# A change to a kernel

A Trainium2 kernel in Tile. Each change is traced through the code before it is run; then its result is given, and at the end why.

## The inputs

The reference program's inputs, by name, type and shape:

~~~text
L0_attn_x: float32 [8, 512, 256]
L0_attn_ln_w: float32 [256]
L0_attn_ln_b: float32 [256]
L0_attn_Wq: float32 [256, 256]
L0_attn_Wk: float32 [256, 256]
L0_attn_Wv: float32 [256, 512]
L0_attn_Wg: float32 [256, 512]
L0_attn_g_norm_w: float32 [128]
L0_attn_Wo: float32 [512, 256]
L0_ffn_wqkv: float32 [2, 256, 1536]
L0_ffn_q_scale: float32 [2, 64]
L0_ffn_k_scale: float32 [2, 64]
L0_ffn_wo: float32 [2, 512, 256]
L0_ffn_ln_g: float32 [2, 256]
L0_ffn_ln_b: float32 [2, 256]
L0_ffn_w1: float32 [2, 256, 1364]
L0_ffn_b1: float32 [2, 1364]
L0_ffn_w2: float32 [2, 682, 256]
L0_ffn_b2: float32 [2, 256]
L1_attn_W_DQ: float32 [256, 64]
L1_attn_W_UQ: float32 [64, 256]
L1_attn_W_QR: float32 [64, 128]
L1_attn_W_DKV: float32 [256, 64]
L1_attn_W_UK: float32 [64, 256]
L1_attn_W_UV: float32 [64, 256]
L1_attn_W_KR: float32 [256, 8]
L1_attn_W_O: float32 [256, 256]
L1_ffn_gate_w: float32 [256, 8]
L1_ffn_w1: float32 [8, 256, 1024]
L1_ffn_w2: float32 [8, 1024, 256]
~~~

## The kernel

This version passes the check below. Parts that the changes do not touch are left out, as marked.

~~~python
import math
from contextlib import ExitStack
import numpy as np
import concourse.bass as bass
import concourse.tile as tile
from concourse import mybir
F16 = mybir.dt.float16
F32 = mybir.dt.float32
U32, I32 = mybir.dt.uint32, mybir.dt.int32
AF = mybir.ActivationFunctionType
ALU = mybir.AluOpType
AX = mybir.AxisListType
PSUM = bass.MemoryType.PSUM
DRAM = bass.MemoryType.DRAM
P = 128
B, T, D = 8, 512, 256
NB = T // P
EPS = 1e-5
TS = 128
STRIDE = 4096 + TS
NDYN = 63
NT = 4096 // TS
ROW = 258
FREE = 8 * STRIDE
# ... lines 25 to 32 left out
    cos, sin = np.cos(ang), np.sin(ang)
# ... lines 34 to 43 left out
    base = ((half + f32(0.4 * 64)) / f32(1.4 * 64)).astype(f32)
# ... lines 45 to 54 left out
    cos, sin = np.repeat(np.cos(ang), 2, -1), np.repeat(np.sin(ang), 2, -1)
# ... lines 56 to 74 left out
def host_layout(x):
# ... lines 76 to 86 left out
    w1, b1 = f["L0_ffn_w1"], f["L0_ffn_b1"]
    w1p = np.zeros((2, D, 11 * P), np.float32)
    b1p = np.zeros((2, 11 * P), np.float32)
    for dst, src in ((w1p, w1), (b1p, b1)):
# ... lines 91 to 104 left out
    o["x_wu"] = np.concatenate([wu, wu], 0)
    o["x_wo"] = a["W_O"]
    o["e_gate"] = f["L1_ffn_gate_w"]
# ... lines 108 to 138 stand in the diff
    for n, a in {**host_layout(inputs), **host_constants()}.items():
        arrays[f"in_{n}_dram"] = np.ascontiguousarray(a)
        A[n] = nc.dram_tensor(f"in_{n}_dram", a.shape, mybir.dt.from_np(a.dtype), kind="ExternalInput").ap()
# ... lines 142 to 146 left out
def tokens(ap):
    return ap.rearrange("(n p) d -> p n d", p=P)
class Rows:
    def __init__(self, W, tag):
        self.tiles = [W.t([P, 2, D], F32, tag) for i in range(2)]
    def __call__(self, n):
        return self.tiles[n // 2][:, n % 2, :]
# ... lines 154 to 157 left out
        for kk, c0, c1, v in self.parts:
            if kk == k and c0 <= c and c + n <= c1:
                return v[:, i, c - c0 : c - c0 + n]
        raise KeyError((k, c, n))
class Work:
# ... lines 163 to 169 stand in the diff
class Program:
    def __init__(self, nc, tc, ctx, A, out, tap, nb):
        self.nc, self.tc, self.ctx, self.A, self.out, self.tap, self.nb = nc, tc, ctx, A, out, tap, nb
        self.cp = ctx.enter_context(tc.tile_pool(name="const", bufs=1))
        self.drp = ctx.enter_context(tc.tile_pool(name="dram", bufs=1, space=DRAM))
        self.psp = ctx.enter_context(tc.tile_pool(name="ps", space=PSUM))
        self.wk = ctx.enter_context(tc.tile_pool(name="wk"))
        self.n = 0
# ... lines 178 to 183 stand in the diff
        return f"{s}_{self.n}"
    def ps(self, use, dt=F32):
        return self.psp.tile([P, 512 if dt == F32 else 1024], dt, tag=use, name=self.name(use), bufs=PS.get(use))
    def t(self, shape, dt, tag, small=None):
        size = 4 if dt in (F32, U32, I32) else 2
        n = math.prod(shape[1:])
        words = -(-n * size // 4)
        if small or (small is None and words < 256):
            if tag not in self.rings:
                k = RINGS.get(tag, RING)
                self.rings[tag] = [self.small_at, k, 0]
                self.small_at += k * words
                assert self.small_at <= SMALL, tag
            at, k, i = self.rings[tag]
            self.rings[tag][2] += 1
            v = self.small[:, at + (i % k) * words : at + (i % k + 1) * words]
        else:
            v = self.wk.tile([P, -(-words // UNIT) * UNIT], F32, tag=tag, name=self.name(tag), bufs=CAPS.get(tag))[:, :words]
        v = v[: shape[0]]
        if dt != F32:
            v = v.bitcast(dt)[:, :n]
        if len(shape) > 2:
            names = "abcdefg"[: len(shape) - 1]
            v = v.rearrange(f"p ({' '.join(names)}) -> p {' '.join(names)}", **{c: d for c, d in zip(names[1:], shape[2:])})
# ... lines 208 to 227 stand in the diff
            s = at[0]
            if s[2] is None:
                if not jobs:
# ... lines 231 to 249 stand in the diff
            self.nc.tensor.matmul(ps, l, r, start=(k == 0), stop=(k == len(pairs) - 1))
    def mm3(self, ps, terms):
        self.mm(ps, [m for lh, ll, rh, rl in terms for m in ((lh, rh), (lh, rl), (ll, rh))])
    def stack_heads(self, hl, dst, heads, bank, use):
        pt = self.ps(bank, F16)
# ... lines 255 to 260 left out
    def rows_dma(self, rows, dram, store=False):
        for i, v in enumerate(rows.tiles):
            d = dram[:, 2 * i : 2 * i + 2, :]
            if store:
                self.dma(d, v)
            else:
                self.dma(v, d)
    def split_weight(self, w, hi, lo, sc):
        self.nc.scalar.activation(hi, w, AF.Copy if isinstance(sc, float) else AF.Identity, scale=sc)
        self.nc.vector.scalar_tensor_tensor(lo, w, sc, hi, ALU.mult, ALU.subtract)
    def prep(self, src, kc, cuts, tag, scale, each=None):
# ... lines 272 to 274 left out
        for c0, c1 in zip(cuts, cuts[1:]):
# ... lines 276 to 290 left out
    def norm(self, W, parts):
        nc = self.nc
        mv = W.t([P, NB, 2], F32, "mv")
        for n in range(NB):
            xs = parts(n)
# ... lines 296 to 302 left out
        nc.gpsimd.tensor_tensor(r[:, 1, :], mv[:, :, 0], r[:, 0, :], ALU.mult)
        nc.gpsimd.tensor_scalar(r[:, 1, :], r[:, 1, :], -1.0, 0.0, ALU.mult, ALU.add)
# ... lines 305 to 320 stand in the diff
        self.dma(self.ident, A["ident"])
        self.ident16 = self.t([P, P], F16, "ident16", small=True)
# ... lines 323 to 340 left out
    def pin(self, ins):
        return self.tc.keep_in_program_order(ins)
    def load(self, out, in_):
        return self.pin(self.dma(out, in_))
    def retention(self):
# ... lines 346 to 352 stand in the diff
            nc.vector.tensor_scalar(gws, lnwb[:, 4:5], 64.0, None, ALU.mult)
            w["WI"] = self.prep(A["r_w"], 2, (0, 512, 1024, 1536), "r_w", lambda k: 64.0)
            for t in ("cos", "sin"):
                w[t] = []
                for n in range(NB):
                    v = self.t([P, 512], F32, "r_" + t)
                    self.dma(v, A["r_" + t][:, n].rearrange("p h d -> p (h d)"))
                    w[t].append(v)
# ... lines 361 to 373 stand in the diff
        nc.gpsimd.tensor_tensor(r2, r2, mv[:, :, 1], ALU.mult)
        nc.gpsimd.tensor_scalar(r2, r2, 1.0, EPS, ALU.mult, ALU.add)
# ... lines 376 to 383 stand in the diff
        for c in range(2):
            ps = self.ps("r_tf")
# ... lines 386 to 394 stand in the diff
            blk = slice(n * P, (n + 1) * P)
            self.mm3(ps, [(th[:, c, blk], tl[:, c, blk], WI(0, c, c0, 512), WI(1, c, c0, 512)) for c in range(2)])
            return ps
        SH = None
        for c in range(2):
            kst = W.t([P, 2, 4, P], F16, "kst")
            qst = W.t([P, 2, 4, P], F16, "qst")
            qsw = W.t([P, 2, 4, P], F16, "qsw")
            v = [W.t([P, 512], F32, "v") for i in range(2)]
            ks, us = [], []
            for i in range(2):
                n = 2 * c + i
                ps = proj(n, 0)
                a = W.t([P, 512], F32, "ra")
                bb = W.t([P, 512], F32, "rb")
                nc.vector.tensor_tensor(a, ps, cos[n], ALU.mult)
# ... lines 411 to 425 stand in the diff
                nc.scalar.activation(tg, ps, AF.Tanh, scale=1.0 / 128)
                u = W.t([P, 512], F32, "u")
# ... lines 428 to 434 left out
            for h in range(4):
# ... lines 436 to 438 left out
                pt = W.t([P, 384], F32, "p")
# ... lines 440 to 445 left out
            for i in range(2):
                n = 2 * c + i
                po = self.ps("r_o")
                for h in range(4):
# ... lines 450 to 452 left out
                        mms += [(ptl[h][:, 256:384], v[1][:, hs])]
                    if c == 1:
# ... lines 455 to 461 stand in the diff
                nc.gpsimd.tensor_tensor(ss, ss, self.mhalf[:, :4], ALU.pow)
                y = W.t([P, 512], F32, "y")
# ... lines 464 to 466 left out
                yield 1.3
                pt = self.ps("r_yt")
# ... lines 469 to 475 stand in the diff
                yield 1.7
            if c == 0:
                SH = W.t([P, 4, P], F16, "SH")
                psu = self.ps("r_u")
# ... lines 480 to 488 left out
        self.rows_dma(x, self.s_d[b], store=True)
# ... lines 490 to 492 left out
        nc, A = self.nc, self.A
        w["qkv"] = self.prep(A["f_wqkv"][l], 2, (0, 512, 1024, 1536), "qkv", lambda k: 64.0)
        qk = self.t([P, 2, 64], F32, "qks")
        src = A["f_qk"][l]
# ... lines 497 to 519 left out
        b1 = self.t([P, 2, 11], F32, "b1")
# ... lines 521 to 527 left out
        nc, A = self.nc, self.A
        W = Work(self, "f")
# ... lines 530 to 559 left out
        self.rows_dma(x0, self.x1_d[b], store=True)
        if "x1" in self.tap:
            self.rows_dma(x0, tokens(self.tap["x1"][b]), store=True)
    def silu_residual(self, W, y, s, x):
        nc = self.nc
        for yt, st, xt in zip(y.tiles, s.tiles, x.tiles):
# ... lines 566 to 572 stand in the diff
        H = 8
        th = W.t([P, 2, T], F16, "th")
        tl = W.t([P, 2, T], F16, "tl")
        self.features(W, "f_tf", lambda n, c: x(n)[:, c * P : (c + 1) * P], True, th, tl)
        yield 1.0
        kst, v, q = {}, {}, {}
# ... lines 579 to 592 left out
    def att_front(self, W, w, n, th, tl, kst, v, q):
        nc = self.nc
        H = 8
        WI, tab = w["qkv"], w["tab"]
        def proj(c0):
            ps = self.ps("f_pj")
            blk = slice(n * P, (n + 1) * P)
            self.mm3(ps, [(th[:, c, blk], tl[:, c, blk], WI(0, c, c0, 512), WI(1, c, c0, 512)) for c in range(2)])
            return ps
        ss = W.t([P, 2, H], F32, "ss")
        rr = W.t([P, 2, H], F32, "rr")
# ... lines 604 to 610 stand in the diff
            nc.gpsimd.tensor_tensor(rr[:, j, :], ss[:, j, :], self.mhalf[:, :H], ALU.pow)
            a = W.t([P, 512], F32, "ra")
            bb = W.t([P, 512], F32, "rb")
            av = a.rearrange("p (h d) -> p h d", h=H)
            cos = tab[n][:, 2 * j, :].unsqueeze(1).to_broadcast([P, H, 64])
            nc.vector.tensor_tensor(av, ps.rearrange("p (h d) -> p h d", h=H), cos, ALU.mult)
            pv, bv = (z.rearrange("p (h s d) -> p h s d", h=H, s=2) for z in (ps, bb))
# ... lines 618 to 635 stand in the diff
        qst = W.t([P, H, P], F16, "qst")
        qsw = W.t([P, H, P], F16, "qsw")
# ... lines 638 to 641 left out
    def att_back(self, W, w, wmask, n, x, kst, v, q):
        nc = self.nc
        H = 8
        qst, qsw, rr = q[n]
# ... lines 646 to 648 left out
        for hp in range(H // 2):
# ... lines 650 to 668 left out
        po = self.ps("f_av")
        for hp in range(H // 2):
# ... lines 671 to 675 left out
            pf = W.t([P, 2, 2, P], F32, "p")
# ... lines 677 to 682 left out
        on = W.t([P, 512], F32, "on")
        nc.vector.tensor_tensor(on.rearrange("p (h d) -> p h d", h=H), po.rearrange("p (h d) -> p h d", h=H), rs.unsqueeze(2).to_broadcast([P, H, 64]), ALU.mult)
        pt = self.ps("f_ot")
# ... lines 686 to 692 stand in the diff
        yield 5.4
    def mlp(self, W, w, x):
        nc = self.nc
        xs = W.t([P, NB, P], F32, "xs")
        self.pin(nc.gpsimd.memset(xs[0:1, 0, :], 0.0))
        for i, v in enumerate(x.tiles):
            self.dma(xs[1:P, 2 * i : 2 * i + 2, :], v[0 : P - 1, :, P:])
            k = 2 - i
            self.dma(xs[0:1, 2 * i + 1 : 2 * i + 1 + k, :], v[P - 1 : P, 0:k, P:])
        r, _ = self.norm(W, lambda n: [x(n)[:, 0:P], xs[:, n, :]])
# ... lines 703 to 709 stand in the diff
        yield 1.0
        W1, b1 = w["w1"], w["b1"]
        def w1(f):
# ... lines 713 to 753 stand in the diff
    def x_setup(self):
        self.xs_d = self.drp.tile([FREE + TS, ROW], F32, tag="xs_d", name="xs_d")
# ... lines 756 to 768 left out
        nc, A = self.nc, self.A
        W = Work(self, "x")
# ... lines 771 to 790 left out
    def latent_batch(self, W, b, WD, WU, WO, WG, tri, ones, tab, toks):
        nc = self.nc
# ... lines 793 to 807 stand in the diff
        th = W.t([P, 2, T], F16, "th")
        tl = W.t([P, 2, T], F16, "tl")
        self.features(W, "x_tf", lambda n, c: xr[n][:, 0, c * P : (c + 1) * P], False, th, tl)
        yield 1.0
        cs = W.pair(T, "cs")
# ... lines 813 to 823 stand in the diff
            self.mm(psq[:, :384], [(cs[0][:, blk], WU(i, 0, 0, 384)) for i in range(2)])
            self.mm3(psq[:, 384:392], [(th[:, c, blk], tl[:, c, blk], WD(0, c, 256, 8), WD(1, c, 256, 8)) for c in range(2)])
            psk = self.ps("x_pj")
            self.mm(psk, [(cs[1][:, blk], WU(i, 0, 384, 512)) for i in range(2)])
            qhl = W.t([P, H, 2, 24], F16, "qhl")
# ... lines 829 to 836 stand in the diff
            for src, lo, m in ((qv[:, :, 16:24], 0, H), (psq[:, 384:392].unsqueeze(1), H, 1)):
                nc.vector.tensor_tensor(ra[:, lo : lo + m, :], src, C.unsqueeze(1).to_broadcast([P, m, 8]), ALU.mult)
# ... lines 839 to 844 left out
            nc.gpsimd.tensor_scalar(khl[:, :, 0, 16:24], kb, 1.0, 0.0, ALU.mult, ALU.add)
            nc.gpsimd.tensor_tensor(khl[:, :, 1, 16:24], kb, khl[:, :, 0, 16:24], ALU.subtract)
# ... lines 847 to 854 stand in the diff
                et = W.t([96, 8, P], F16, "et")
# ... lines 856 to 893 stand in the diff
            blk = slice(n * P, (n + 1) * P)
            ps = self.ps("x_ot")
# ... lines 896 to 901 left out
            nc.vector.tensor_tensor(o.rearrange("p (h d) -> p h d", h=H), pv[:, :, 0:16], rs.unsqueeze(2).to_broadcast([P, H, 16]), ALU.mult)
            pt = self.ps("x_ot")
# ... lines 904 to 913 stand in the diff
            self.rows_dma(so, tokens(self.tap["s1"][b]), store=True)
    def route(self, W, b, th, tl, WG, tri, ones, toks, xr):
        nc = self.nc
        ps = self.ps("x_g")
        lg = W.t([P, NB, 8], F32, "lg")
        for n in range(NB):
            blk = slice(n * P, (n + 1) * P)
# ... lines 921 to 949 left out
        ps = self.ps("x_g")
# ... lines 951 to 958 left out
        for k in range(2):
# ... lines 960 to 964 left out
            for n in range(NB):
                nc.gpsimd.indirect_dma_start(out=self.xs_d, out_offset=bass.IndirectOffsetOnAxis(ap=pos[:, n : n + 1], axis=0), in_=xr[n][:, k, :], in_offset=None)
# ... lines 967 to 981 stand in the diff
        E = 8
        rows = self.t([P, TS // P], F32, "erow")
# ... lines 984 to 1009 left out
        tl_, ex = self.t([P, NDYN, E], F32, "tl_"), self.t([P, NDYN, E], F32, "ex")
        self.load(tl_, A["e_tile"])
        self.load(ex, A["e_exp"])
        le = self.t([P, NDYN, E], F32, "le")
# ... lines 1014 to 1021 left out
        nc.vector.tensor_reduce(tr, le, AX.X, ALU.add)
        nc.vector.tensor_scalar(tr, tr, float(FREE), None, ALU.add)
        nc.vector.tensor_scalar(te, te, 7.0, None, ALU.min)
# ... lines 1025 to 1032 stand in the diff
            ld = self.dma(xt, src)
            ids = self.t([P, 1], U32, "e_ids")
            nc.vector.tensor_copy(ids, xt[:, 256:257])
            ps = self.ps("e_tf")
            for c in range(2):
# ... lines 1038 to 1044 stand in the diff
                ps = self.ps("e_w1")
                for i in range(4):
                    f = 4 * f4 + i
                    self.mm3(ps[:, i * TS : (i + 1) * TS], [(w1(0, c, f), w1(1, c, f), xv[:, 0, c, :], xv[:, 1, c, :]) for c in range(2)])
# ... lines 1049 to 1077 stand in the diff
            self.rows_dma(s1, self.s1_d[b])
            self.rows_dma(x1, self.x1_d[b])
# ... lines 1080 to 1086 stand in the diff
            self.rows_dma(x1, tokens(self.out[b]), store=True)
def kernel(**inputs):
# ... lines 1089 to 1094 left out
~~~

## The check

Each version is built for the chip and then run in the instruction-level simulator with its race detector on. The run must end, and the outputs must be finite and agree with the reference within bounds. A version can fail by a data race, a semaphore race, a deadlock, NaN or inf, wrong values, a read of memory that it has not written, or a refusal by the build. The simulator fills memory that was never written with NaN and refuses most reads of bytes that still belong to an earlier tile. Tile gives a tile its slot at its first write; tiles of one tag take their slots in the order in which the code first writes them, while other ready work may be reordered; a deadlock over slots is found when the kernel is built. The race detector takes semaphore waits and drains, with what follows from them, as order. Queue order serves between TensorE's matmuls and transposes, except in the row-tile case below; on another engine it does not order a compute instruction's write after an earlier compute instruction's read, whatever the distance. It also counts as data races, when nothing orders them, two engines on one PSUM bank and 32-partition quadrant, reads included; two matmuls from different row tiles of one tiling mode into one bank and quadrant; and two Pool instructions in which different Q7 cores both read or both write the same 16 partitions, the cores being counted from each operand's start partition. A wait on an engine's compute instruction covers its earlier compute instructions. Most reads of SBUF or PSUM bytes last written under another tensor's name are refused, padding included.

## Change 1, to the kernel above

~~~diff
--- before.py
+++ after.py
@@ -108,31 +108,37 @@
     o["e_w1"] = f["L1_ffn_w1"]
     o["e_w2"] = f["L1_ffn_w2"]
     return o
-ENGINES = {"r_kst": "v", "r_qst": "a", "r_p": "av", "f_kst": "v", "f_qst": "a", "f_p": "av", "x_qt": "a", "x_kt": "v"}
-STREAMS = 4
-SPACING = {"r": 18.0, "f": 18.0, "x": 20.0, "w": 0.0}
+ENGINES = {
+    "r_kst": "av", "r_qst": "av", "r_p": "av", "f_kst": "v", "f_qst": "a", "f_p": "av", "x_qt": "v", "x_kt": "aav", "x_cl": "v", "e_hh": "av", "e_c1": "v",
+    "e_c2": "v", "e_y": "a", "e_hl": "v", "e_sum": "v", "r_hl": "v", "f_hl": "v", "f_h16": "p", "r_xn": "p", "r_xr": "p", "r_tf": "a", "r_th": "v", "r_tl": "p",
+    "r_add": "p", "r_hh": "a", "r_v": "a", "r_sq": "a", "r_yh": "a", "f_th": "a", "f_sq": "a", "f_add": "p", "f_rr": "p", "f_hh": "a", "f_v": "a", "f_oh": "a",
+    "f_xl": "p", "f_g": "v", "f_hg": "a", "f_sg": "p", "x_th": "a", "x_xn": "p", "x_ct": "a", "x_qh": "a", "x_kh": "a", "x_vz": "a", "x_pa": "a", "x_oh": "a",
+    "x_so": "a", "e_xh": "a", "e_sg": "p",
+}
+STREAMS = {"r": 4, "f": 4, "x": 3, "w": 4}
+SPACING = {"r": 18.0, "f": 18.0, "x": 15.5, "w": 0.0}
 CAPS = {
-    "r_w": 6, "stg": 3, "r_cos": 4, "r_sin": 4, "r_wo": 2, "qkv": 12, "rawtab": 1, "tab": 4, "wo": 4, "w1": 12, "w2": 6, "f_h5": 3,
-    "x_wd": 2, "x_wu": 2, "x_wo": 1, "x_vz": 6, "e_W1": 1, "e_W2": 1,
-    "x": 8, "th": 4, "tl": 4, "xl": 2, "h": 2, "so": 2, "kst": 6, "qst": 4, "qsw": 4, "v": 7, "ra": 2, "rb": 2, "hl": 5, "p": 3, "sq": 1, "y": 1, "yhl": 1,
-    "r_tg": 1, "r_u": 4, "r_SH": 1,
-    "f_sm": 8, "f_xs": 1, "f_g": 2, "f_fin": 4, "f_gate": 1,
-    "x_xrow": 4, "x_cs": 1, "x_QT": 2, "x_KT": 2, "x_qhl": 1, "x_khl": 1, "x_et": 2, "x_oT": 4, "x_pf": 6,
-    "e_x": 3, "e_c1": 2, "e_c2": 2, "e_xhl": 2, "e_hh": 2, "e_hl": 2, "e_g": 2, "e_y": 2, "e_y1": 2, "e_y2": 2, "e_s1": 2, "e_x1": 2, "e_gate": 2, "tl_": 1, "ex": 1, "le": 1,
+    "stg": 5, "tl_": 1, "ex": 1, "le": 1,
+    "r_w": 6, "r_cos": 4, "r_sin": 4, "r_wo": 2, "r_tg": 1, "r_u": 4, "r_SH": 1,
+    "r_x": 8, "r_xr": 2, "r_th": 4, "r_tl": 4, "r_tf": 2, "r_kst": 6, "r_qst": 4, "r_qsw": 4, "r_v": 7, "r_ra": 2, "r_rb": 2, "r_hl": 5, "r_p": 3, "r_sq": 1, "r_y": 1, "r_yhl": 1,
+    "qkv": 12, "rawtab": 1, "tab": 4, "wo": 4, "w1": 12, "w2": 6, "f_sm": 8, "f_xs": 1, "f_g": 12, "f_fin": 4, "f_gate": 1,
+    "f_x": 8, "f_th": 4, "f_tl": 4, "f_xl": 2, "f_h": 2, "f_kst": 6, "f_qst": 4, "f_qsw": 4, "f_v": 7, "f_ra": 2, "f_rb": 2, "f_hl": 5, "f_p": 3, "f_sq": 1, "f_on": 1, "f_ohl": 1,
+    "x_wd": 2, "x_wu": 2, "x_wo": 1, "x_vz": 8, "x_xrow": 7, "x_cs": 1, "x_QT": 24, "x_KT": 24, "x_qhl": 4, "x_khl": 3, "x_et": 3, "x_oT": 3, "x_pf": 20,
+    "x_x": 8, "x_th": 3, "x_tl": 4, "x_o": 1, "x_ohl": 1, "x_so": 2,
+    "e_W1": 4, "e_W2": 4, "e_x": 3, "e_stg": 4, "e_c1": 2, "e_c2": 2, "e_xhl": 3, "e_hh": 2, "e_hl": 2, "e_g": 2, "e_y": 2, "e_y1": 2, "e_y2": 2, "e_s1": 2, "e_x1": 2, "e_gate": 2,
 }
 PS = {
     "r_tf": 1, "r_pj": 2, "r_tr": 1, "r_sc": 2, "r_o": 1, "r_yt": 1, "r_wo": 1, "r_u": 1,
     "f_b": 1, "f_tf": 1, "f_pj": 1, "f_tr": 1, "f_sc": 1, "f_av": 1, "f_pt": 1, "f_ot": 1, "f_wo": 1, "f_w1": 1, "f_w2": 1,
-    "x_tf": 1, "x_pj": 2, "x_tr": 1, "x_g": 1, "x_sc": 2, "x_av": 1, "x_ot": 1,
-    "e_tf": 1, "e_w1": 2, "e_w2": 2,
+    "x_tf": 2, "x_pj": 2, "x_tr": 1, "x_g": 1, "x_sc": 3, "x_av": 3, "x_ot": 4,
+    "e_tf": 2, "e_w1": 2, "e_w2": 2,
 }
-SHARED = {t: t for t in "x th tl kst qst qsw v ra rb hl p sq y yhl xl h so".split()}
-SHARED |= {"xr": "xl", "tf": "h", "on": "y", "o": "y", "ohl": "yhl"}
 SMALL, RING = 3800, 4
 RINGS = {t: 1 for t in "ident ident16 mhalf iota8 base8 epad run toks lnwb gws x_wg trif ones xtab tri tei wmask gt kts cnt nt end endt off te tr erow".split()}
 RINGS |= {t: 2 for t in "x_rxa x_rxb x_lg x_eq x_oh0 x_oh1 x_row x_o16 qks b1 gb gs".split()}
 RINGS |= {t: 10 for t in "f_ss f_rr f_mx".split()}
 UNIT = 520
+ROOM = 0
 def build(nc, inputs, stages="RFXE", taps=(), nb=B):
     arrays = {}
     A = {}
@@ -163,7 +169,7 @@
     def __init__(self, prog, phase):
         self.prog, self.phase = prog, phase
     def t(self, shape, dt, tag):
-        return self.prog.t(shape, dt, SHARED.get(tag) or f"{self.phase}_{tag}")
+        return self.prog.t(shape, dt, f"{self.phase}_{tag}")
     def pair(self, n, tag):
         v = self.t([P, 2, n], F16, tag)
         return v[:, 0, :], v[:, 1, :]
@@ -178,6 +184,8 @@
         self.turn = {}
         self.small = self.cp.tile([P, SMALL], F32, tag="small", name="small")
         self.small_at = 0
+        if ROOM:
+            self.cp.tile([P, ROOM], F32, tag="room", name="room")
         self.rings = {}
     def name(self, s):
         self.n += 1
@@ -208,20 +216,36 @@
         return v
     def dma(self, out, in_):
         return self.nc.sync.dma_start(out, in_)
-    def copy(self, use, out, in_):
+    def whose(self, use):
         e = ENGINES[use]
         i = self.turn.get(use, 0)
         self.turn[use] = i + 1
-        e = e[i % len(e)]
+        return e[i % len(e)]
+    def engine(self, use):
+        return {"v": self.nc.vector, "p": self.nc.gpsimd, "a": self.nc.scalar}[self.whose(use)]
+    def copy(self, use, out, in_):
+        e = self.whose(use)
         if e == "a":
             self.nc.scalar.copy(out, in_)
         elif e == "v":
             self.nc.vector.tensor_copy(out, in_)
         else:
             self.nc.gpsimd.tensor_scalar(out, in_, 1.0, 0.0, ALU.mult, ALU.add)
+    def affine(self, use, out, in_, scale, bias):
+        e = self.whose(use)
+        if e == "a":
+            self.nc.scalar.activation(out, in_, AF.Identity, bias=bias, scale=scale)
+        else:
+            (self.nc.vector if e == "v" else self.nc.gpsimd).tensor_scalar(out, in_, scale, bias, ALU.mult, ALU.add)
+    def square(self, use, out, in_):
+        if self.whose(use) == "a":
+            self.nc.scalar.activation(out, in_, AF.Square)
+        else:
+            self.nc.vector.tensor_tensor(out, in_, in_, ALU.mult)
     def streams(self, jobs):
         jobs = list(jobs)[::-1]
-        at = [[0.0, i, None] for i in range(STREAMS)]
+        at = [[0.0, i, None, None] for i in range(max(STREAMS.values()))]
+        here = {p: 0 for p in STREAMS}
         last = 0.0
         while at:
             at.sort(key=lambda a: a[:2])
@@ -231,19 +255,24 @@
                     at.pop(0)
                     continue
                 phase, gen = jobs[-1]
+                if here[phase] >= STREAMS[phase]:
+                    s[0] = min(a[0] for a in at if a[2]) + 0.01
+                    continue
                 if s[0] < last + SPACING[phase]:
                     s[0] = last + SPACING[phase]
                     if len(at) > 1 and s[0] > at[1][0]:
                         continue
                 jobs.pop()
                 last = s[0]
-                s[2] = gen()
+                s[2], s[3] = gen(), phase
+                here[phase] += 1
             try:
                 s[0] += next(s[2])
             except StopIteration:
                 s[2] = None
-    def split(self, hi, lo, ps):
-        self.nc.scalar.copy(hi, ps)
+                here[s[3]] -= 1
+    def split(self, use, hi, lo, ps):
+        self.copy(use, hi, ps)
         self.nc.vector.tensor_tensor(lo, ps, hi, ALU.subtract)
     def mm(self, ps, pairs):
         for k, (l, r) in enumerate(pairs):
@@ -305,16 +334,17 @@
         return r, mv
     def features(self, W, bank, src, shift, th, tl):
         nc = self.nc
+        use = bank[:2] + "th"
         for c in range(2):
             ps = self.ps(bank)
             for n in range(NB):
                 nc.tensor.transpose(ps[:, n * P : (n + 1) * P], src(n, c), self.ident)
             if shift and c == 1:
-                self.split(th[:, c, 1:T], tl[:, c, 1:T], ps[:, 0 : T - 1])
+                self.split(use, th[:, c, 1:T], tl[:, c, 1:T], ps[:, 0 : T - 1])
                 self.pin(nc.gpsimd.memset(th[:, c, 0:1], 0.0))
                 self.pin(nc.gpsimd.memset(tl[:, c, 0:1], 0.0))
             else:
-                self.split(th[:, c, :], tl[:, c, :], ps)
+                self.split(use, th[:, c, :], tl[:, c, :], ps)
     def emit(self, stages):
         nc, A, tc = self.nc, self.A, self.tc
         self.ident = self.t([P, P], F32, "ident", small=True)
@@ -346,7 +376,11 @@
         nc, A = self.nc, self.A
         W = Work(self, "r")
         w = {}
+        xs = {}
         def weights():
+            for b in range(min(2, self.nb)):
+                xs[b] = Rows(W, "x")
+                self.rows_dma(xs[b], tokens(A["x"][b]))
             lnwb = w["lnwb"] = self.t([P, 5], F32, "lnwb")
             self.dma(lnwb, A["r_lnwb"])
             gws = self.t([P, 1], F32, "gws")
@@ -361,13 +395,15 @@
             w["WO"] = self.prep(A["r_wo"], 4, (0, 256), "r_wo", lambda k: gws[:, 0:1])
             yield 0.0
         def job(b):
-            return lambda: self.retention_batch(W, b, **w)
+            return lambda: self.retention_batch(W, b, xs, **w)
         return [("w", weights)] + [("r", job(b)) for b in range(self.nb)]
-    def retention_batch(self, W, b, WI, WO, lnwb, cos, sin):
+    def retention_batch(self, W, b, xs, WI, WO, lnwb, cos, sin):
         nc = self.nc
         gam = [1.0 - 2.0 ** (-5 - h) for h in range(4)]
-        x = Rows(W, "x")
-        self.rows_dma(x, tokens(self.A["x"][b]))
+        if b not in xs:
+            xs[b] = Rows(W, "x")
+            self.rows_dma(xs[b], tokens(self.A["x"][b]))
+        x = xs[b]
         r, mv = self.norm(W, lambda n: [x(n)])
         r2 = W.t([P, NB], F32, "r2")
         nc.gpsimd.tensor_tensor(r2, r[:, 0, :], r[:, 0, :], ALU.mult)
@@ -376,8 +412,8 @@
         nc.gpsimd.tensor_tensor(r2, r2, self.mhalf[:, :NB], ALU.pow)
         xr = Rows(W, "xr")
         for n in range(NB):
-            nc.gpsimd.tensor_scalar(x(n), x(n), r[:, 0, n : n + 1], r[:, 1, n : n + 1], ALU.mult, ALU.add)
-            nc.gpsimd.tensor_scalar(xr(n), x(n), r2[:, n : n + 1], 0.0, ALU.mult, ALU.add)
+            self.affine("r_xn", x(n), x(n), r[:, 0, n : n + 1], r[:, 1, n : n + 1])
+            self.affine("r_xr", xr(n), x(n), r2[:, n : n + 1], 0.0)
         self.rows_dma(x, self.xn_d[b], store=True)
         th = W.t([P, 2, T], F16, "th")
         tl = W.t([P, 2, T], F16, "tl")
@@ -386,9 +422,9 @@
             for n in range(NB):
                 nc.tensor.transpose(ps[:, n * P : (n + 1) * P], xr(n)[:, c * P : (c + 1) * P], self.ident)
             tf = W.t([P, T], F32, "tf")
-            nc.scalar.activation(tf, ps, AF.Identity, bias=lnwb[:, 2 + c : 3 + c], scale=lnwb[:, c : c + 1])
-            nc.vector.tensor_copy(th[:, c, :], tf)
-            nc.gpsimd.tensor_tensor(tl[:, c, :], tf, th[:, c, :], ALU.subtract)
+            self.affine("r_tf", tf, ps, lnwb[:, c : c + 1], lnwb[:, 2 + c : 3 + c])
+            self.copy("r_th", th[:, c, :], tf)
+            self.engine("r_tl").tensor_tensor(tl[:, c, :], tf, th[:, c, :], ALU.subtract)
         yield 1.0
         def proj(n, c0):
             ps = self.ps("r_pj")
@@ -411,15 +447,15 @@
                 pv, bv, sv = (z.rearrange("p (h s d) -> p h s d", h=8, s=2) for z in (ps, bb, sin[n]))
                 for s in range(2):
                     nc.vector.tensor_tensor(bv[:, :, s, :], pv[:, :, 1 - s, :], sv[:, :, s, :], ALU.mult)
-                nc.gpsimd.tensor_tensor(a, a, bb, ALU.add)
+                self.engine("r_add").tensor_tensor(a, a, bb, ALU.add)
                 hl = W.t([P, 8, 2, 64], F16, "hl")
                 av = a.rearrange("p (h d) -> p h d", h=8)
-                nc.scalar.copy(hl[:, :, 0, :], av)
-                nc.vector.tensor_tensor(hl[:, :, 1, :], av, hl[:, :, 0, :], ALU.subtract)
+                self.copy("r_hh", hl[:, :, 0, :], av)
+                self.engine("r_hl").tensor_tensor(hl[:, :, 1, :], av, hl[:, :, 0, :], ALU.subtract)
                 ks.append(a)
                 yield 1.3
                 ps = proj(n, 512)
-                nc.scalar.activation(v[i], ps, AF.Copy, scale=1.0 / 64)
+                self.affine("r_v", v[i], ps, 1.0 / 64, 0.0)
                 yield 1.3
                 ps = proj(n, 1024)
                 tg = W.t([P, 512], F32, "tg")
@@ -455,7 +491,7 @@
                         mms += [(q[:, i, h, :], SH[:, h, :]) for q in (qst, qsw)]
                     self.mm(po[:, hs], mms)
                 sq = W.t([P, 512], F32, "sq")
-                nc.scalar.activation(sq, po, AF.Square)
+                self.square("r_sq", sq, po)
                 ss = W.t([P, 4], F32, "ss")
                 nc.vector.tensor_reduce(ss, sq.rearrange("p (h d) -> p h d", h=4), AX.X, ALU.add)
                 nc.gpsimd.tensor_scalar(ss, ss, 256.0 / 128, 256.0 * EPS * 128 * 128, ALU.mult, ALU.add)
@@ -469,7 +505,7 @@
                 for k in range(4):
                     nc.tensor.transpose(pt[:, k * P : (k + 1) * P], y[:, k * P : (k + 1) * P], self.ident)
                 yh, yl = W.pair(512, "yhl")
-                self.split(yh, yl, pt)
+                self.split("r_yh", yh, yl, pt)
                 pw = self.ps("r_wo")
                 self.mm3(pw[:, :256], [(yh[:, k * P : (k + 1) * P], yl[:, k * P : (k + 1) * P], WO(0, k, 0, 256), WO(1, k, 0, 256)) for k in range(4)])
                 nc.vector.scalar_tensor_tensor(x(n), pw[:, :256], 1.0 / 512, x(n), ALU.mult, ALU.add)
@@ -566,7 +602,7 @@
             g = W.t([P, 2, D], F32, "gate")
             nc.scalar.activation(g, yt, AF.Tanh, scale=0.5)
             nc.vector.scalar_tensor_tensor(g, g, 1.0, yt, ALU.add, ALU.mult)
-            nc.gpsimd.tensor_tensor(st, st, g, ALU.mult)
+            self.engine(W.phase + "_sg").tensor_tensor(st, st, g, ALU.mult)
             nc.vector.scalar_tensor_tensor(xt, st, 0.5, xt, ALU.mult, ALU.add)
     def attention(self, W, w, wmask, x):
         nc = self.nc
@@ -604,7 +640,7 @@
         for j in (1, 0):
             ps = proj(512 * j)
             sq = W.t([P, 512], F32, "sq")
-            nc.scalar.activation(sq, ps, AF.Square)
+            self.square("f_sq", sq, ps)
             nc.vector.tensor_reduce(ss[:, j, :], sq.rearrange("p (h d) -> p h d", h=H), AX.X, ALU.add)
             f = (1.0 / 16, 1.0 / 1024)[j]
             nc.vector.tensor_scalar(ss[:, j, :], ss[:, j, :], f, 4096e-24 * f, ALU.mult, ALU.max)
@@ -618,18 +654,18 @@
             for s in range(2):
                 sin = tab[n][:, 2 * j + 1, 32 * s : 32 * s + 32].unsqueeze(1).to_broadcast([P, H, 32])
                 nc.vector.tensor_tensor(bv[:, :, s, :], pv[:, :, 1 - s, :], sin, ALU.mult)
-            nc.gpsimd.tensor_tensor(a, a, bb, ALU.add)
+            self.engine("f_add").tensor_tensor(a, a, bb, ALU.add)
             if j == 1:
-                nc.gpsimd.tensor_tensor(av, av, rr[:, 1, :].unsqueeze(2).to_broadcast([P, H, 64]), ALU.mult)
+                self.engine("f_rr").tensor_tensor(av, av, rr[:, 1, :].unsqueeze(2).to_broadcast([P, H, 64]), ALU.mult)
             hl = W.t([P, H, 2, 64], F16, "hl")
-            nc.scalar.copy(hl[:, :, 0, :], av)
-            nc.vector.tensor_tensor(hl[:, :, 1, :], av, hl[:, :, 0, :], ALU.subtract)
+            self.copy("f_hh", hl[:, :, 0, :], av)
+            self.engine("f_hl").tensor_tensor(hl[:, :, 1, :], av, hl[:, :, 0, :], ALU.subtract)
             yield 1.3
             if j == 1:
                 hlk = hl
                 ps = proj(1024)
                 v[n] = W.t([P, 512], F32, "v")
-                nc.scalar.copy(v[n], ps)
+                self.copy("f_v", v[n], ps)
                 yield 1.3
         kst[n] = W.t([P, H, P], F16, "kst")
         self.stack_heads(hlk, kst[n], H, "f_tr", "f_kst")
@@ -686,7 +722,7 @@
         for k in range(4):
             nc.tensor.transpose(pt[:, k * P : (k + 1) * P], on[:, k * P : (k + 1) * P], self.ident)
         oh, ol = W.pair(512, "ohl")
-        self.split(oh, ol, pt)
+        self.split("f_oh", oh, ol, pt)
         pw = self.ps("f_wo")
         self.mm3(pw[:, :256], [(oh[:, k * P : (k + 1) * P], ol[:, k * P : (k + 1) * P], w["wo"](0, k, 0, 256), w["wo"](1, k, 0, 256)) for k in range(4)])
         nc.vector.scalar_tensor_tensor(x(n), pw[:, :256], 1.0 / 4096, x(n), ALU.mult, ALU.add)
@@ -703,7 +739,7 @@
         xl = Rows(W, "xl")
         for n in range(NB):
             for c, src in enumerate((x(n)[:, 0:P], xs[:, n, :])):
-                nc.gpsimd.tensor_scalar(xl(n)[:, c * P : (c + 1) * P], src, r[:, 0, n : n + 1], r[:, 1, n : n + 1], ALU.mult, ALU.add)
+                self.affine("f_xl", xl(n)[:, c * P : (c + 1) * P], src, r[:, 0, n : n + 1], r[:, 1, n : n + 1])
         th = W.t([P, 2, T], F16, "th")
         tl = W.t([P, 2, T], F16, "tl")
         self.features(W, "f_tf", lambda n, c: xl(n)[:, c * P : (c + 1) * P], False, th, tl)
@@ -713,41 +749,48 @@
             ps = self.ps("f_w1")
             self.mm3(ps, [(W1(0, c, f * P, P), W1(1, c, f * P, P), th[:, c, :], tl[:, c, :]) for c in range(2)])
             return ps
-        g = W.t([P, 6, T], F32, "g")
-        g16 = g.bitcast(F16).rearrange("p f (s t) -> p f s t", s=2)
-        self.pin(nc.gpsimd.memset(g[32:64, 5, :], 0.0))
+        g = [W.t([P, T], F32, "g") for f in range(6)]
+        g16 = [v.bitcast(F16).rearrange("p (s t) -> p s t", s=2) for v in g]
+        self.pin(nc.gpsimd.memset(g[5][32:64], 0.0))
+        self.pin(nc.gpsimd.memset(g16[5][64:65, 0, :], 64.0))
+        self.pin(nc.gpsimd.memset(g16[5][64:65, 1, :], 0.0))
         prem = w1(10)
-        nc.vector.tensor_scalar(g[0:42, 5, :], prem[64:106], 1.0 / 64, b1[64:106, 0, 10:11], ALU.mult, ALU.add)
+        nc.vector.tensor_scalar(g[5][0:42], prem[64:106], 1.0 / 64, b1[64:106, 0, 10:11], ALU.mult, ALU.add)
         arem = W.t([P, T], F32, "h")
         nc.scalar.activation(arem[0:42], prem[0:42], AF.Identity, bias=b1[0:42, 1, 10:11])
         yield 1.3
+        late = []
         for f in range(5):
             ps = w1(5 + f)
-            nc.vector.tensor_scalar(g[:, f, :], ps, 1.0 / 64, b1[:, 0, 5 + f : 6 + f], ALU.mult, ALU.add)
+            e = self.whose("f_g")
+            if e == "g":
+                nc.scalar.activation(g[f], ps, AF.Gelu, bias=b1[:, 0, 5 + f : 6 + f], scale=1.0 / 64)
+            else:
+                late.append(f)
+                if e == "v":
+                    nc.vector.tensor_scalar(g[f], ps, 1.0 / 64, b1[:, 0, 5 + f : 6 + f], ALU.mult, ALU.add)
+                else:
+                    nc.scalar.activation(g[f], ps, AF.Identity, bias=b1[:, 0, 5 + f : 6 + f], scale=1.0 / 64)
             yield 1.3
-        nc.scalar.activation(g[:, 0:5, :], g[:, 0:5, :], AF.Gelu)
-        nc.scalar.activation(g[0:42, 5, :], g[0:42, 5, :], AF.Gelu)
+        for f in late:
+            nc.scalar.activation(g[f], g[f], AF.Gelu)
+        nc.scalar.activation(g[5][0:42], g[5][0:42], AF.Gelu)
         h = W.t([P, T], F32, "h")
-        nc.gpsimd.tensor_tensor(h[0:42], arem[0:42], g[0:42, 5, :], ALU.mult)
-        h5 = W.t([P, 2, T], F16, "h5")
-        self.pin(nc.gpsimd.memset(h5[32:64, :, :], 0.0))
-        self.pin(nc.gpsimd.memset(h5[64:65, 0, :], 64.0))
-        self.pin(nc.gpsimd.memset(h5[64:65, 1, :], 0.0))
-        nc.scalar.copy(h5[0:42, 0, :], h[0:42])
-        nc.vector.tensor_tensor(h5[0:42, 1, :], h[0:42], h5[0:42, 0, :], ALU.subtract)
+        nc.gpsimd.tensor_tensor(h[0:42], arem[0:42], g[5][0:42], ALU.mult)
+        nc.scalar.copy(g16[5][0:42, 0, :], h[0:42])
+        nc.vector.tensor_tensor(g16[5][0:42, 1, :], h[0:42], g16[5][0:42, 0, :], ALU.subtract)
         for f in range(5):
             ps = w1(f)
             h = W.t([P, T], F32, "h")
-            nc.vector.scalar_tensor_tensor(h, ps, b1[:, 1, f : f + 1], g[:, f, :], ALU.add, ALU.mult)
-            nc.scalar.copy(g16[:, f, 0, :], h)
-            nc.gpsimd.tensor_tensor(g16[:, f, 1, :], h, g16[:, f, 0, :], ALU.subtract)
+            nc.vector.scalar_tensor_tensor(h, ps, b1[:, 1, f : f + 1], g[f], ALU.add, ALU.mult)
+            self.copy("f_hg", g16[f][:, 0, :], h)
+            self.engine("f_h16").tensor_tensor(g16[f][:, 1, :], h, g16[f][:, 0, :], ALU.subtract)
             yield 1.3
         W2 = w["w2"]
         for n in range(NB):
             ps = self.ps("f_w2")
             blk = slice(n * P, (n + 1) * P)
-            terms = [(g16[:, k, 0, blk], g16[:, k, 1, blk], W2(0, k, 0, 256), W2(1, k, 0, 256)) for k in range(5)]
-            terms.append((h5[0:65, 0, blk], h5[0:65, 1, blk], W2(0, 5, 0, 256)[0:65], W2(1, 5, 0, 256)[0:65]))
+            terms = [(g16[k][:r, 0, blk], g16[k][:r, 1, blk], W2(0, k, 0, 256)[:r], W2(1, k, 0, 256)[:r]) for k, r in enumerate((P, P, P, P, P, 65))]
             self.mm3(ps[:, :256], terms)
             nc.vector.scalar_tensor_tensor(x(n), ps[:, :256], 1.0 / 4096, x(n), ALU.mult, ALU.add)
             yield 2.0
@@ -793,15 +836,13 @@
         vz = []
         H = 16
         R2 = 1.0 / math.sqrt(24.0)
-        SEG = (768, 384, 128, 0)
-        PW = 1280
         x = Rows(W, "x")
         self.rows_dma(x, self.x1_d[b])
         r, _ = self.norm(W, lambda n: [x(n)])
         xr = [W.t([P, 2, ROW], F32, "xrow") for n in range(NB)]
         for n in range(NB):
             for k in range(2):
-                nc.gpsimd.tensor_scalar(xr[n][:, k, 0:D], x(n), r[:, 0, n : n + 1], r[:, 1, n : n + 1], ALU.mult, ALU.add)
+                self.affine("x_xn", xr[n][:, k, 0:D], x(n), r[:, 0, n : n + 1], r[:, 1, n : n + 1])
         if "xn1" in self.tap:
             for n in range(NB):
                 self.dma(self.tap["xn1"][b, n * P : (n + 1) * P, :], xr[n][:, 0, 0:D])
@@ -813,11 +854,11 @@
         for j, ct in enumerate(cs):
             ps = self.ps("x_pj")
             self.mm3(ps, [(WD(0, c, j * P, P), WD(1, c, j * P, P), th[:, c, :], tl[:, c, :]) for c in range(2)])
-            nc.scalar.copy(ct, ps)
+            self.copy("x_ct", ct, ps)
             nc.vector.tensor_tensor(ct[64:128], ps[64:128], ct[64:128], ALU.subtract)
         yield 2.6
-        QT = [W.t([96, NB, 8, P], F16, "QT") for par in range(2)]
-        KT = [W.t([96, NB, 8, P], F16, "KT") for par in range(2)]
+        QT = [[W.t([96, 8, P], F16, "QT") for n in range(NB)] for par in range(2)]
+        KT = [[W.t([96, 8, P], F16, "KT") for n in range(NB)] for par in range(2)]
         for n in range(NB):
             blk = slice(n * P, (n + 1) * P)
             psq = self.ps("x_pj")
@@ -829,8 +870,8 @@
             khl = W.t([P, H, 2, 24], F16, "khl")
             qv = psq[:, :384].rearrange("p (h d) -> p h d", h=H)
             kv = psk[:, 0:256].rearrange("p (h d) -> p h d", h=H)
-            self.split(qhl[:, :, 0, 0:16], qhl[:, :, 1, 0:16], qv[:, :, 0:16])
-            self.split(khl[:, :, 0, 0:16], khl[:, :, 1, 0:16], kv)
+            self.split("x_qh", qhl[:, :, 0, 0:16], qhl[:, :, 1, 0:16], qv[:, :, 0:16])
+            self.split("x_kh", khl[:, :, 0, 0:16], khl[:, :, 1, 0:16], kv)
             C, S = tab[:, n, 0, :], tab[:, n, 1, :]
             ra = W.t([P, 17, 8], F32, "rxa")
             rb = W.t([P, 17, 8], F32, "rxb")
@@ -847,8 +888,8 @@
             vz.append(W.t([P, H, 32], F32, "vz"))
             self.pin(nc.gpsimd.memset(vz[n][:, :, 16:32], 0.0))
             nc.gpsimd.memset(vz[n][:, :, 16:17], 1.0)
-            nc.scalar.copy(vz[n][:, :, 0:16], psk[:, 256:512].rearrange("p (h d) -> p h d", h=H))
-            for hl, dst, use in ((qhl, QT, "x_qt"), (khl, KT, "x_kt")):
+            self.copy("x_vz", vz[n][:, :, 0:16], psk[:, 256:512].rearrange("p (h d) -> p h d", h=H))
+            for hl, use in ((qhl, "x_qt"), (khl, "x_kt")):
                 pt = self.ps("x_tr", F16)
                 for hp in range(8):
                     nc.tensor.transpose(pt[:96, hp * P : (hp + 1) * P], hl[:, 2 * hp : 2 * hp + 2].rearrange("p h s d -> p (h s d)"), self.ident16)
@@ -856,38 +897,47 @@
                 self.copy(use, et, pt[:96].rearrange("p (h t) -> p h t", h=8))
                 for par in range(2):
                     p0 = 48 * par
-                    self.dma(dst[par][0:48, n], et[p0 : p0 + 48])
                     if hl is qhl:
-                        self.dma(dst[par][48:96, n], et[p0 : p0 + 48])
+                        for d in (0, 48):
+                            self.dma(QT[par][n][d : d + 48], et[p0 : p0 + 48])
                     else:
-                        self.dma(dst[par][48:72, n], et[p0 + 24 : p0 + 48])
-                        self.dma(dst[par][72:96, n], et[p0 : p0 + 24])
+                        kt = KT[par][n]
+                        self.dma(kt[0:48], et[p0 : p0 + 48])
+                        self.dma(kt[48:72], et[p0 + 24 : p0 + 48])
+                        self.dma(kt[72:96], et[p0 : p0 + 24])
             yield 2.0
         self.route(W, b, th, tl, WG, tri, ones, toks, xr)
         yield 1.0
         oT = [W.t([P, T], F32, "oT") for g in range(4)]
         for g in range(4):
             pfs = []
-            for h in range(4 * g, 4 * g + 4):
-                par, hp = h % 2, h // 2
-                pf = W.t([P, PW], F32, "pf")
-                pfs.append(pf)
-                for j in range(NB):
-                    w = T - P * j
-                    ps = self.ps("x_sc")
-                    nc.tensor.matmul(ps[:, :w], KT[par][:, j, hp, :], QT[par][:, j:, hp, :], start=True, stop=True)
-                    nc.vector.tensor_scalar(pf[:, SEG[j] : SEG[j] + w], ps[:, :w], 80.0, -80.0, ALU.min, ALU.max)
-                nc.scalar.activation(pf, pf, AF.Exp, scale=R2)
-                for a, bstep in ((0, 128), (384, 384)):
-                    d = pf[:, a : a + 2 * bstep].rearrange("p (k t) -> p k t", k=2)[:, :, 0:P]
-                    nc.gpsimd.affine_select(out=d, in_=d, pattern=[[0, 2], [1, P]], compare_op=ALU.is_ge, fill=0.0, base=0, channel_multiplier=-1)
-                yield 0.6
+            for hp in range(2 * g, 2 * g + 2):
+                two = W.t([P, 2, 256], F32, "pf")
+                ps2 = self.ps("x_sc")
+                for par in range(2):
+                    def scores(ps, j):
+                        for n in range(j, NB):
+                            nc.tensor.matmul(ps[:, (n - j) * P : (n - j + 1) * P], KT[par][j][:, hp, :], QT[par][n][:, hp, :], start=True, stop=True)
+                    t0, t13 = W.t([P, T], F32, "pf"), W.t([P, T], F32, "pf")
+                    pfs.append((t0, t13[:, 0:384], two[:, par], t13[:, 384:512]))
+                    ps0, ps13 = self.ps("x_sc"), self.ps("x_sc")
+                    scores(ps0, 0)
+                    scores(ps13, 1)
+                    scores(ps13[:, 384:], 3)
+                    scores(ps2[:, 256 * par :], 2)
+                    done = [(ps0, t0, t0[:, 0:P], 1), (ps13, t13, t13.rearrange("p (k t) -> p k t", k=4)[:, 0::3, :], 2)]
+                    if par == 1:
+                        done.append((ps2, two.rearrange("p k t -> p (k t)"), two[:, :, 0:P], 2))
+                    for ps, v, d, k in done:
+                        nc.scalar.activation(v, ps, AF.Exp, scale=R2)
+                        self.engine("x_cl").tensor_scalar(v, v, math.exp(80.0 * R2), math.exp(-80.0 * R2), ALU.min, ALU.max)
+                        nc.gpsimd.affine_select(out=d, in_=d, pattern=[[0, k], [1, P]][2 - k :], compare_op=ALU.is_ge, fill=0.0, base=0, channel_multiplier=-1)
+                    yield 0.6
             pa = self.ps("x_av")
             for j in range(NB):
-                w = T - P * j
                 for i in range(4):
-                    nc.tensor.matmul(pa[32 * i : 32 * i + 32, P * j :], vz[j][:, 4 * g + i, :], pfs[i][:, SEG[j] : SEG[j] + w], start=(j == 0), stop=(j == NB - 1), tile_position=(0, 32 * i))
-            nc.scalar.copy(oT[g], pa)
+                    nc.tensor.matmul(pa[32 * i : 32 * i + 32, P * j :], vz[j][:, 4 * g + i, :], pfs[i][j], start=(j == 0), stop=(j == NB - 1), tile_position=(0, 32 * i))
+            self.copy("x_pa", oT[g], pa)
             yield 2.1
         so = Rows(W, "so")
         for n in range(NB):
@@ -904,10 +954,10 @@
             for c in range(2):
                 nc.tensor.transpose(pt[:, c * P : (c + 1) * P], o[:, c * P : (c + 1) * P], self.ident)
             oh, ol = W.pair(2 * P, "ohl")
-            self.split(oh, ol, pt[:, : 2 * P])
+            self.split("x_oh", oh, ol, pt[:, : 2 * P])
             pw = self.ps("x_ot")
             self.mm3(pw[:, :256], [(oh[:, c * P : (c + 1) * P], ol[:, c * P : (c + 1) * P], WO(0, c, 0, 256), WO(1, c, 0, 256)) for c in range(2)])
-            nc.scalar.copy(so(n), pw[:, :256])
+            self.copy("x_so", so(n), pw[:, :256])
             yield 1.3
         self.rows_dma(so, self.s1_d[b], store=True)
         if "s1" in self.tap:
@@ -967,15 +1017,15 @@
     def expert_weights(self, e, W1, W2):
         A = self.A
         for k in range(8):
-            s = self.t([P, 512], F32, "stg")
+            s = self.t([P, 512], F32, "e_stg")
             if k < 4:
                 c, o = k // 2, 512 * (k % 2)
                 self.load(s, A["e_w1"][e, c * P : (c + 1) * P, o : o + 512])
-                hl = [W1[:, e, i, c, o : o + 512] for i in range(2)]
+                hl = [W1[i][c][:, e, o : o + 512] for i in range(2)]
             else:
                 k -= 4
                 self.load(s.rearrange("p (k d) -> p k d", k=2), A["e_w2"][e, 2 * k * P : 2 * (k + 1) * P, :].rearrange("(k p) d -> p k d", p=P))
-                hl = [W2[:, e, i, 2 * k : 2 * k + 2, :].rearrange("p k d -> p (k d)") for i in range(2)]
+                hl = [W2[i][k // 2][:, e, 512 * (k % 2) : 512 * (k % 2) + 512] for i in range(2)]
             self.split_weight(s, hl[0], hl[1], 64.0)
     def experts(self):
         nc, tc, A = self.nc, self.tc, self.A
@@ -1025,8 +1075,7 @@
         tri, tei = self.t([P, NDYN], I32, "tri"), self.t([P, NDYN], I32, "tei")
         nc.vector.tensor_copy(tri, tr)
         nc.vector.tensor_copy(tei, te)
-        W1 = self.t([P, 8, 2, 2, 1024], F16, "e_W1")
-        W2 = self.t([P, 8, 2, 8, D], F16, "e_W2")
+        W1, W2 = ([[self.t([P, 8, 1024], F16, t) for c in range(2)] for i in range(2)] for t in ("e_W1", "e_W2"))
         last, loads = [], []
         def tile_(w1, w2, src):
             xt = self.t([P, ROW], F32, "e_x")
@@ -1038,7 +1087,7 @@
                 nc.tensor.transpose(ps[:, c * TS : (c + 1) * TS], xt[:, c * P : (c + 1) * P], self.ident)
             loads.append(ld)
             xv = self.t([P, 2, 2, TS], F16, "e_xhl")
-            self.split(xv[:, 0].rearrange("p c t -> p (c t)"), xv[:, 1].rearrange("p c t -> p (c t)"), ps[:, : 2 * TS])
+            self.split("e_xh", xv[:, 0].rearrange("p c t -> p (c t)"), xv[:, 1].rearrange("p c t -> p (c t)"), ps[:, : 2 * TS])
             hh = self.t([P, 8, TS], F16, "e_hh")
             hl = self.t([P, 8, TS], F16, "e_hl")
             for f4 in range(2):
@@ -1049,29 +1098,37 @@
                 g = self.t([P, 4 * TS], F32, "e_g")
                 nc.scalar.activation(g, ps, AF.Gelu, scale=1.0 / 64)
                 gh = hh[:, 4 * f4 : 4 * f4 + 4, :].rearrange("p f t -> p (f t)")
-                nc.vector.tensor_copy(gh, g)
-                nc.vector.tensor_tensor(hl[:, 4 * f4 : 4 * f4 + 4, :].rearrange("p f t -> p (f t)"), g, gh, ALU.subtract)
+                self.copy("e_hh", gh, g)
+                self.engine("e_hl").tensor_tensor(hl[:, 4 * f4 : 4 * f4 + 4, :].rearrange("p f t -> p (f t)"), g, gh, ALU.subtract)
             y = self.t([P, D], F32, "e_y")
             ps = self.ps("e_w2")
             self.mm3(ps[:, :D], [(hh[:, f, :], hl[:, f, :], w2(0, f), w2(1, f)) for f in range(8)])
-            last.append(nc.vector.tensor_scalar(y, ps[:, :D], xt[:, 257:258], None, ALU.mult))
+            if self.whose("e_y") == "v":
+                last.append(nc.vector.tensor_scalar(y, ps[:, :D], xt[:, 257:258], None, ALU.mult))
+            else:
+                last.append(nc.scalar.activation(y, ps[:, :D], AF.Copy, scale=xt[:, 257:258]))
             nc.gpsimd.indirect_dma_start(out=self.yb_d, out_offset=bass.IndirectOffsetOnAxis(ap=ids, axis=0), in_=y, in_offset=None, bounds_check=2 * B * T - 1, oob_is_err=False)
         for e in range(E):
             self.expert_weights(e, W1, W2)
-            tile_(lambda i, c, f: W1[:, e, i, c, f * P : (f + 1) * P], lambda i, f: W2[:, e, i, f, :], self.xs_d[e * STRIDE : e * STRIDE + TS, :])
-        W1f = W1.rearrange("p e i c f -> p (e i c f)")
-        W2f = W2.rearrange("p e i f d -> p (e i f d)")
-        cps = []
+            tile_(lambda i, c, f: W1[i][c][:, e, f * P : (f + 1) * P], lambda i, f: W2[i][f // 4][:, e, f % 4 * D : (f % 4 + 1) * D], self.xs_d[e * STRIDE : e * STRIDE + TS, :])
+        cps = {}
         for t in range(NDYN):
-            with tc.issue_after((cps or last)[-1].ins):
-                ev = nc.vector.value_load(tei[0:1, t : t + 1], min_val=0, max_val=E - 1)
+            who = {}
+            for e in sorted(set(ENGINES["e_c1"] + ENGINES["e_c2"])):
+                with tc.issue_after((cps.get(e) or last[-1]).ins):
+                    who[e] = {"v": nc.vector, "a": nc.scalar}[e].value_load(tei[0:1, t : t + 1], min_val=0, max_val=E - 1)
             with tc.issue_after(loads[-3].ins):
                 rv = nc.sync.value_load(tri[0:1, t : t + 1], min_val=0, max_val=FREE)
-            c1 = self.t([P, 2, 2, 1024], F16, "e_c1")
-            c2 = self.t([P, 2, 8, D], F16, "e_c2")
-            cps.append(nc.vector.tensor_copy(c1.rearrange("p i c f -> p (i c f)"), W1f[:, bass.ds(ev * 4096, 4096)]))
-            nc.vector.tensor_copy(c2.rearrange("p i f d -> p (i f d)"), W2f[:, bass.ds(ev * 4096, 4096)])
-            tile_(lambda i, c, f: c1[:, i, c, f * P : (f + 1) * P], lambda i, f: c2[:, i, f, :], self.xs_d[bass.ds(rv, TS), :])
+            c1, c2 = ([[v[:, i, c, :] for c in range(2)] for i in range(2)] for v in (self.t([P, 2, 2, 1024], F16, u) for u in ("e_c1", "e_c2")))
+            mine = {}
+            for u, cc, src in (("e_c1", c1, W1), ("e_c2", c2, W2)):
+                for i in range(2):
+                    for c in range(2):
+                        e = self.whose(u)
+                        ins = {"v": nc.vector.tensor_copy, "a": nc.scalar.copy}[e](cc[i][c], src[i][c].rearrange("p e f -> p (e f)")[:, bass.ds(who[e] * 1024, 1024)])
+                        mine.setdefault(e, ins)
+            cps.update(mine)
+            tile_(lambda i, c, f: c1[i][c][:, f * P : (f + 1) * P], lambda i, f: c2[i][f // 4][:, f % 4 * D : (f % 4 + 1) * D], self.xs_d[bass.ds(rv, TS), :])
         W = Work(self, "e")
         for b in range(self.nb):
             y1, y2, s1, x1 = (Rows(W, t) for t in ("y1", "y2", "s1", "x1"))
@@ -1080,7 +1137,7 @@
             self.rows_dma(y1, tokens(self.yb_d[b * T : (b + 1) * T, :]))
             self.rows_dma(y2, tokens(self.yb_d[(B + b) * T : (B + b + 1) * T, :]))
             for u, v in zip(y1.tiles, y2.tiles):
-                nc.gpsimd.tensor_tensor(u, u, v, ALU.add)
+                self.engine("e_sum").tensor_tensor(u, u, v, ALU.add)
             if "moe" in self.tap:
                 self.rows_dma(y1, tokens(self.tap["moe"][b]), store=True)
             self.silu_residual(W, y1, s1, x1)
~~~

### Trace

1. Hunks in order.
- Constants: `ENGINES` gains per-use entries, `STREAMS` becomes a dict, `CAPS` is rewritten per phase, `PS` rises for x and `e_tf`, `SHARED` goes, `ROOM = 0`.
- `Work.t`: every tag is now phase-prefixed.
- `__init__`: the `room` tile is skipped.
- Helpers: `whose`, `engine`, `affine`, `square`; `streams` limits jobs per phase; `split` takes a use.
- `features`: the use is `bank[:2] + "th"`.
- Retention: x of batches 0 and 1 is loaded in `weights`; fixed engines become table lookups.
- Attention and `silu_residual`: table lookups.
- `mlp`: `g` becomes six tiles; `h5` is folded into `g[5]`.
- `latent_batch`: QT and KT become per-block tiles; scores are repacked; the clamp moves after Exp.
- Experts: `e_stg`; W1 and W2 become four tiles each; the dynamic copies are split; `y` moves to ScalarE.

2. Table keys. `features` gives "f_th" and "x_th"; `silu_residual` gives "f_sg" and "e_sg". All are in `ENGINES`. Uses reached through `engine()` hold only "v" or "p", so no `tensor_tensor` lands on ScalarE. Every use with a PSUM source (among them `r_tf`, `r_v`, `f_v`, `x_ct`, `x_pa`, `x_so`, the split uses) holds "a" or "v"; GpSimd gets no PSUM operand. `r_sq` and `f_sq` are "a", so the form with two PSUM inputs is never emitted. Tags `r_xr`, `r_tf`, `f_on`, `f_ohl`, `x_o`, `x_ohl`, `x_so` have caps.

3. Engine changes that matter. `affine("r_v", ...)` is an Identity activation with immediate bias 0.0 and scale 1/64, the same value as before. `e_y` is `AF.Copy` with `scale=xt[:, 257:258]`; `split_weight` avoids Copy for pointer scales, which raises the question of legality. The Trainium skill, "ScalarE: Activation LUTs", states that scale may be a per-partition pointer operand; it also does not spell out Copy's special operand handling, so this stays a risk of refusal, not a finding.

4. `streams`. Can `min(a[0] for a in at if a[2])` be empty? It runs only when `here[phase] >= STREAMS[phase]`, so at least three jobs of that phase hold generators. The waiting slot moves 0.01 past the earliest running one, which then advances. The loop terminates.

5. `mlp`, the bytes of `g[5]`. `g[5][32:64]` is zeroed as F32; row 64 gets hi 64.0 and lo 0.0; rows 0:42 are then written by `tensor_scalar`, a write-after-write on 32:42 inside one tile, which Tile tracks. Gelu runs on 0:42, `h` reads them, and the hi/lo writes replace rows 0:42. The matmul reads `[:65]`: rows 0:42 data, 42:64 zeros (F32 zero is two F16 zeros), row 64 the bias row. This equals the old `h5`. The three memsets are Pool instructions on disjoint partitions or bytes: 32:64, and row 64 twice with the same start, so the same core counts both times. The comprehension's `r` is local to it. `f_g` 12 slots hold two batches; each batch writes `g[5]` first, and frees all six after the W2 loop.

6. Scores, values. For head h = 2·hp + par, `pfs` is appended in order hp, par, so i matches head 4g + i. `ps13`: j=1 fills columns 0:384 (n=1..3), j=3 fills 384:512. `ps2`: j=2 fills 256·par to 256·par+256. Every matmul has `start=True, stop=True`, so clearing bits loses no partial sum. Widths 512, 384, 256, 128 match `pa[:, P*j:]`. Masks: `t0[:, 0:P]` with pattern `[[1, P]]` (k=1, slice `[1:]`); `t13` blocks 0 and 3; `two[:, :, 0:P]`. These are the four diagonal blocks. Clamping after Exp is monotone-equivalent: exp(80·R2) = exp(16.3). Exp overflows only for a score above about 433; the printed lines do not bound the scores, and the clamp would pull inf back.

7. `x_sc` slots, 3. First writes in code order: ps0, ps13, ps2 (par 0), all three slots. Par 1 needs ps0' and ps13' while ps2 stays live until its par-1 read. ps0 and ps13 of par 0 are released by their Exp, which needs only `pf` slots. So par 1 gets two slots, `ps2` completes, and three suffice for one stream. With interleaved streams, `yield 0.6` falls between par 0 and par 1, so stream A holds ps2. Stream B then writes ps0, ps13 in the two free slots; its ps2 is written next, after the Exp of B's ps0 frees a slot. A and B hold two slots. A at par 1 uses the last slot for ps0', its Exp frees it, then ps13'. On TensorE the wait is only on ScalarE work for earlier tiles, so this still moves. With three x streams all inside that window, three ps2 tiles would hold all slots and deadlock. Does that occur? A batch spends 1.0 + 2.6 + 8.0 + 1.0 = 12.6 before the scores, 4 × (2.4 + 2.1) = 18 in them, 5.2 after. Starts are at least 15.5 apart; the third batch enters scores at 31 + 12.6 = 43.6, after the first left at 30.6. At most two batches overlap there.

8. `x_pf` slots, 20. One group allocates 2 × (1 + 4) = 10 tiles, all live until `pa` finishes. Two overlapping batches need 20. `two` is [P, 2, 256] F32, 512 words, so it comes from the pool. The count closes exactly.

9. QT/KT, 24 each. A batch holds 8 from time 3.6 to 30.6; with spacing 15.5 two batches overlap, 16 tiles. All 96 rows are written: 0:48 and 48:96, or 0:48, 48:72, 72:96. `x_vz` 8: four per batch from 3.6 to 30.6, two batches, 8. `x_oT` 3 with four tiles per batch: `oT[0..3]` are all written in the g loop, and read in the `so` loop after it.

10. Does `x_oT` = 3 close? The read of `oT` stands in lines 896 to 901, which are left out. The printed code shows no read of `oT[g]` inside the g loop, and the per-n loop that follows builds `o` over all 16 heads for block n, so it needs all four groups; each `oT[g]` spans all T columns and is live until n = 3. The shape [P, 512] F32 is 512 words, not small, so `CAPS["x_oT"]` applies. The passing value was 4, one per group. `self.copy("x_pa", oT[3], pa)` needs a fourth slot. A slot frees only when `oT[0]` has been read for n = 3. That PSUM tile for n = 0 is normalised over H = 16 heads, needing `oT[3]`. Could the transposes of `oT[0]` for all n run ahead? `x_ot` rises to 4, but tiles of that tag are first written in code order: ps(0), pt(0), pw(0), ps(1). pt(0) depends on `o`, which depends on `oT[3]`; ps(1) comes after pt(0). So `oT[0]` cannot be released before `oT[3]` is written. The cycle holds.

11. Remaining places. `x_xrow` 7: four tiles from 0 to 12.6, no overlap at 15.5. Experts: offsets `who*1024` with e ≤ 7 end at 8192; `W2[i][k // 2]` columns 512·(k%2) match `f // 4`, `f % 4 * D`. `r_x` 8 covers four batches. The PSUM sum for x is now 16 tiles against 8 banks; the passing r total was already 10, so these values act as caps and their sum does not decide the space.

12. Forecast. The `oT` cycle of step 10 holds on every schedule and is found at the build as a slot deadlock. The Copy with a pointer scale is only a possible refusal and ranks below it.

Verdict before the run: it deadlocks (chance of passing: 22 in 100).

### Result

The version produced NaN or inf.

~~~text
NonfiniteError: dt.float32@x_sc_4090_22043_set:[[512, 128], [1, 512]]_acted has 32281 nonfinite elements, 49.25689697265625%
~~~

## Trying a fix

The message names an activation's result on a whole [128, 512] `x_sc` bank: 32281 of 65536 values nonfinite, 49.26%. The only printed activation reading `x_sc` is `nc.scalar.activation(v, ps, AF.Exp, scale=R2)`, which the change moved ahead of the clamp. With R2 = 1/sqrt(24), fp32 exp overflows above a score of about 434.6; a share just under half likely means large scores of either sign, the positive ones overflowing. Step 6 names that threshold but relies on the later `ALU.min` to pull inf back. The check refuses the inf where Exp writes it. A repair must bound the score to ±80 before Exp, while PSUM is read into `v`; one loop serves all three banks. No other printed Exp precedes its clamp.

~~~diff
--- before.py
+++ after.py
@@ -930,6 +930,6 @@
                         done.append((ps2, two.rearrange("p k t -> p (k t)"), two[:, :, 0:P], 2))
                     for ps, v, d, k in done:
-                        nc.scalar.activation(v, ps, AF.Exp, scale=R2)
-                        self.engine("x_cl").tensor_scalar(v, v, math.exp(80.0 * R2), math.exp(-80.0 * R2), ALU.min, ALU.max)
+                        self.engine("x_cl").tensor_scalar(v, ps, 80.0, -80.0, ALU.min, ALU.max)
+                        nc.scalar.activation(v, v, AF.Exp, scale=R2)
                         nc.gpsimd.affine_select(out=d, in_=d, pattern=[[0, k], [1, P]][2 - k :], compare_op=ALU.is_ge, fill=0.0, base=0, channel_multiplier=-1)
                     yield 0.6
~~~

Exp now sees at most 80·R2, about 16.3, so its result stays finite, and the values are those of the passing order. `x_cl` is "v", so VectorE may read PSUM; the packed banks, tile counts and space stay as they were. An `x_sc` slot is now freed by VectorE instead of ScalarE, which can alter the schedule. The build got past the slots before, so the main risk is a later fault that the stop at Exp hid. Chance of passing: 85 in 100.

The patched version passed the check.

The pass confirms that the inf came from the unclamped Exp, though the patched version was not run on a chip. The patch cures the fault: no score above 80 reaches Exp. It gives up the change's Exp straight from PSUM; the packed banks and `x_cl` stay. The try's "must bound the score to ±80 before Exp" is stricter than finiteness needs: any upper bound of at least 80 and below the overflow threshold, placed before Exp, would do, with the later clamp kept for the values. That the scores are large is inferred from the message, since no score is printed.

## Why change 1 failed

The deciding rule comes from the check and the message: a nonfinite activation result stops the run, whatever follows it. Before the change, `ALU.min` with 80.0 on the raw scores protected these lines, since it ran before Exp.

On a chip the later `min` with `math.exp(80.0 * R2)` would likely return the same bounded values. This was not run. The Trainium skill, "ScalarE activation tables: per-element evaluation and per-set limits", says that inputs above the high threshold select a saturation cubic.

The trace in hindsight. Step 6 reached the line and dismissed it: "the printed lines do not bound the scores, and the clamp would pull inf back." It assumed that only final outputs must be finite, yet the check lists NaN or inf as a failure of its own, and the message reports it in an intermediate.

Steps 10 and 12 come to a false conclusion: "The cycle holds." The failing version built and ran, and the patched version also keeps `"x_oT": 3`. Step 10 inferred how `oT` is read from lines it had itself noted as left out, and the forecast rested on that inference. Why 3 suffices is not shown.

The `AF.Copy` with a pointer scale from step 3 stands in the patched version and was not refused.

To carry over. When a change moves a clamp from before an Exp, or before any other operation that can overflow, to after it, compute the input at which fp32 overflows. Unless the input is known to stay below that value, an inf in the intermediate is possible, and this check refuses it even if a later `min` would remove it.
